# A change to a kernel

A Trainium2 kernel in raw Bass. Each change is traced through the code before it is run; then its result is given, and at the end why.

## The inputs

From the reference program:

~~~python
kernel_name = 'mk_cond_seq_d2_seqx_r4_797be2'
~~~

The reference program's inputs, by name, type and shape:

~~~text
x: float32 [8, 256, 256]
cond_256: float32 [8, 64]
fside_BxS_0: float32 [8, 256]
L0_cond_Wd: float32 [128, 256]
L0_cond_bd: float32 [128]
L0_cond_Wu: float32 [256, 128]
L0_cond_bu: float32 [256]
L0_cond_Wdd: float32 [32768, 64]
L0_cond_bdd: float32 [32768]
L0_cond_Wdu: float32 [32768, 64]
L0_cond_bdu: float32 [32768]
L1_cond_W_t1: float32 [256, 64]
L1_cond_b_t1: float32 [256]
L1_cond_W_t2: float32 [256, 256]
L1_cond_b_t2: float32 [256]
L1_cond_W_c: float32 [1536, 256]
L1_cond_b_c: float32 [1536]
L1_cond_W_qkv: float32 [768, 256]
L1_cond_b_qkv: float32 [768]
L1_cond_W_o: float32 [256, 256]
L1_cond_b_o: float32 [256]
L1_cond_W_f1: float32 [1024, 256]
L1_cond_b_f1: float32 [1024]
L1_cond_W_f2: float32 [256, 1024]
L1_cond_b_f2: float32 [256]
~~~

## The kernel

This version passes the check below. Parts that the changes do not touch are left out, as marked.

~~~python
import concourse.bass as bass
from concourse import mybir
from contextlib import ExitStack
FP32 = mybir.dt.float32
F32R = mybir.dt.float32r
ALU = mybir.AluOpType
ACT = mybir.ActivationFunctionType
AX = mybir.AxisListType
B = 8
P = 256
D = 256
BN = 128
HC = 64
NH, DH = 16, 16
F = 1024
KT = D // 128
# ... lines 17 to 20 left out
G, HALF, PP = 2, 2, 4
SET = G * HALF
STK = 3 * DH
# ... lines 24 to 31 left out
C_BC = C_EMB + KT * B
# ... lines 33 to 35 left out
T_G1, T_QB, T_KB, T_VB, T_G2, T_F1 = 0, 2, 4, 6, 8, 10
NPAR = 18
NPAR_A = 6
# ... lines 39 to 42 left out
B_Q, B_K, B_V = 1, 2, 0
M0, M1 = 3, 4
VAL = 5
X, Y = 6, 7
F1_BANKS = (Y, X, Y, X)
def build(nc, x_tok, x_feat, cols_in, hbd_in, ident_in, base_in, small_w, wc_in, wqkv_in, wf1_in, wdelta_in,
          wf2_in, wo_in, rows_in, bcrow_in, out):
    ctx = ExitStack()
    with ctx:
        def sb(name, shape, dt=FP32):
            return ctx.enter_context(nc.sbuf_tensor(name, shape, dt))
        def sem(name):
            return ctx.enter_context(nc.semaphore(name))
        wqkv = [sb(f"wqkv_{p}", [128, KT, 3 * D], F32R) for p in ("hi", "lo")]
        wo = [sb(f"wo_{p}", [128, KT, D], F32R) for p in ("hi", "lo")]
        wf1 = [sb(f"wf1_{p}", [128, KT, F], F32R) for p in ("hi", "lo")]
        wf2 = [sb(f"wf2_{p}", [128, FT, D], F32R) for p in ("hi", "lo")]
        k_stack = [sb(f"k_stack{i}", [128, PP, G, P], F32R) for i in range(2)]
        q_stack = [sb(f"q_stack{i}", [128, HALF, PP, G, P], F32R) for i in range(2)]
# ... lines 62 to 67 stand in the diff
        qk_parts = g_hi[:, :, :].rearrange("p (w h g) n -> p w h g n", w=2, h=2)
        arena = sb("arena", [128, 6656])
        wc = arena[:, 0:3072].rearrange("p (k n) -> p k n", k=KT)
        wqkv_f = arena[:, 3072:4608].rearrange("p (k n) -> p k n", k=KT)
        wt1 = arena[0:HC, 4608:4864]
        wt2 = arena[:, 4864:5376].rearrange("p (k n) -> p k n", k=KT)
        cond_t = arena[0:HC, 5376:5376 + B]
        wf1_f = ring[:, NCHUNK % RING, :].rearrange("p (k n) -> p k n", k=KT)
# ... lines 76 to 82 stand in the diff
        o_tok = tile(3072)
        a12 = [tile(3584), tile(4096)]
        v_aug = [arena[:, 4608 + i * 1024:5632 + i * 1024].rearrange("p (t h n) -> p t h n", t=TT, h=NH)
                 for i in range(2)]
        o_aug = sb("o_aug", [128, SET, P])
# ... lines 88 to 91 left out
        wd_cur = base[:, 768:1024].rearrange("p (k n) -> p k n", k=KT)
        a1bo = base[:, 0:256]
        a2bf2 = base[:, 256:512]
        h1T = [sb(f"h1T_{p}", [128, KT, P], F32R) for p in ("hi", "lo")]
        h2T = [sb(f"h2T_{p}", [128, KT, P], F32R) for p in ("hi", "lo")]
        oT = [sb(f"oT_{p}", [128, KT, P], F32R) for p in ("hi", "lo")]
# ... lines 98 to 102 left out
        par_a = sb("par_a", [128, NPAR_A])
        par_t = [sb(f"par_t{i}", [128, NPAR - NPAR_A]) for i in range(2)]
        s1 = sb("s1", [128, KT, B])
        z2 = sb("z2", [128, KT, B])
        s2 = sb("s2", [128, KT, B])
        mod = sb("mod", [128, 8, B])
        negmax = sb("negmax", [128, TT, NH])
        negmaxT = sb("negmaxT", [NH, P], F32R)
# ... lines 111 to 116 left out
        mv2 = sb("mv2", [128, TT, 2])
        ve1 = sb("ve1", [128, TT])
        ve2 = sb("ve2", [128, TT])
# ... lines 120 to 125 stand in the diff
        qk_scr = nc.dram_tensor("qk_scr", (2, 128, 3, G * P), FP32).ap()
        a_scr = nc.dram_tensor("a_scr", (B, 2 * D), FP32).ap()
# ... lines 128 to 134 stand in the diff
        (pe_cond, act_cond, dve_cond, w_hi, w_lo, init_done, pool_init, ones_set) = map(sem, (
            "pe_cond", "act_cond", "dve_cond", "w_hi", "w_lo", "init_done", "pool_init",
            "ones_set"))
        (xb_ready, wd_ready, pa_ready, pt_ready, down_done, relu_ready, up_done, x1_ready, st1_ready, rs1_ready,
         h1_ready, h1tr_done, h1T_hi, h1T_lo, q_done, q_hi, q_lo, k_done, k_hi, k_lo, v_done, v_ready) = map(sem, (
            "xb_ready", "wd_ready", "pa_ready", "pt_ready", "down_done", "relu_ready", "up_done", "x1_ready",
            "st1_ready", "rs1_ready", "h1_ready", "h1tr_done", "h1T_hi", "h1T_lo", "q_done", "q_hi", "q_lo",
            "k_done", "k_hi", "k_lo", "v_done", "v_ready"))
        (q_saved, k_saved, q_stacked, k_stacked, sm_done, sm_read, mtr_done, negmaxT_ready, m_stacked, st_done,
         exp_done, pv_done, o_copied, otr_done, rden_ready, o_ready, ontr_done, oT_hi, oT_lo, wo_done) = map(sem, (
# ... lines 145 to 147 left out
        (abias_ready, x2base_ready, a1o_ready, x2_ready, st2_ready, rs2_ready, h2_ready, x2b_ready, h2tr_done, h2T_hi,
         h2T_lo, f1_done, gelu_done, g_hi_done, g_lo_done, f2_done, a2y_ready, x3_ready, ve1_ready, ve2_ready,
         bns1_ready, bns2_ready) = map(sem, (
            "abias_ready", "x2base_ready", "a1o_ready", "x2_ready", "st2_ready", "rs2_ready", "h2_ready", "x2b_ready",
            "h2tr_done", "h2T_hi", "h2T_lo", "f1_done", "gelu_done", "g_hi_done", "g_lo_done", "f2_done",
            "a2y_ready", "x3_ready", "ve1_ready", "ve2_ready",
            "bns1_ready", "bns2_ready"))
        def nth(b, n, k):
            return b * n + k
        def real(b):
            return not isinstance(b, int) or 0 <= b < B
        def later(b, n=1):
            return not isinstance(b, int) or b >= n
# ... lines 161 to 164 left out
        def _(sp):
            def load_chunk(n):
# ... lines 167 to 170 left out
                sp.dma_start(ring[:, n % RING, 0:src.shape[1]], src).then_inc(ld_ring[n % RING], 16)
            def load_front(b, par_):
                if later(b):
                    sp.wait_ge(down_done, nth(b, 1, 0))
                sp.dma_start(xT, x_feat[bass.ds(b, 1)].rearrange("o (k p) n -> p (o k) n", p=128)).then_inc(ld_xT, 16)
                if later(b, 2):
                    sp.wait_ge(x1_saved, nth(b - 1, 16, 0))
# ... lines 178 to 180 left out
            def save_x1(b, par_):
                sp.wait_ge(x1_ready, nth(b, 1, 1))
                sp.dma_start(x1_scr[bass.ds(b, 1)].rearrange("o (t p) n -> p (o t) n", p=128), x_in[par_])\
                  .then_inc(x1_saved, 16)
            def store(b, par_):
                sp.wait_ge(x3_ready, nth(b, 1, 1))
                sp.dma_start(out[bass.ds(b, 1)].rearrange("o (t p) n -> p (o t) n", p=128), x2[par_])\
                  .then_inc(stored, 16)
            def load_residual(b, par_):
                if later(b, 2):
                    sp.wait_ge(stored, nth(b - 1, 16, 0))
                if not real(b + 2):
                    sp.wait_ge(x1_saved, nth(b, 16, 16))
                sp.dma_start(x2[par_], x1_scr[bass.ds(b, 1)].rearrange("o (t p) n -> p (o t) n", p=128))\
                  .then_inc(ld_x2, 16)
                sp.dma_start(a12[par_].rearrange("p t n -> p (t n)"),
                             a_scr[bass.ds(b, 1), :].to_broadcast([128, 2 * D])).then_inc(ld_a12, 16)
            def save_qk(b, w, hi, lo, saved, stacked):
# ... lines 199 to 201 left out
                sp.wait_ge(hi, nth(b, 1, 1))
                sp.dma_start(qk_scr[w, :, first:second + 1:second - first],
                             qk_parts[:, w, 0].rearrange("p g n -> p (g n)").unsqueeze(1)
                             .to_broadcast([128, 2, G * P]).bitcast(FP32)).then_inc(saved, 16)
                sp.wait_ge(lo, nth(b, 1, 1))
                sp.dma_start(qk_scr[w, :, last], qk_parts[:, w, 1].rearrange("p g n -> p (g n)").bitcast(FP32))\
                  .then_inc(saved, 16)
            def stack(b, w, dst, saved, done):
                sp.wait_ge(saved, nth(b, 32, 32))
                for half in range(HALF):
                    at = half * STK
                    to = dst[at:at + STK, half] if w == 0 else dst[at:at + STK]
                    for part in range(3):
                        sp.dma_start(to[part * DH:(part + 1) * DH].rearrange("d j g n -> d j (g n)").bitcast(FP32),
                                     qk_scr[w, half * 64:half * 64 + 64, part].rearrange("(j d) n -> d j n", d=DH))\
                          .then_inc(done, 16)
            def phase1(i, par_):
                if real(i + 2):
                    load_front(i + 2, par_)
                if real(i + 1):
                    save_qk(i + 1, 0, q_hi, q_lo, q_saved, q_stacked)
                if real(i):
                    sp.wait_ge(negmaxT_ready, nth(i, 1, 1))
                    sp.dma_start(q_stack[par_][MROW:MROW + 1].rearrange("o a j g n -> o (a j g) n").bitcast(FP32),
                                 negmaxT[:, :].bitcast(FP32)).then_inc(m_stacked, 16)
                if real(i + 1):
                    save_qk(i + 1, 1, k_hi, k_lo, k_saved, k_stacked)
                    stack(i + 1, 0, q_stack[1 - par_], q_saved, q_stacked)
                    stack(i + 1, 1, k_stack[1 - par_], k_saved, k_stacked)
            def phase2(i, par_):
                if real(i - 2):
                    store(i - 2, par_)
                if real(i):
                    load_residual(i, par_)
                if real(i + 2):
                    save_x1(i + 2, par_)
# ... lines 238 to 250 left out
            sp.dma_start(rows[:, :, :], rows_in).then_inc(ld_rows, 16)
# ... lines 252 to 260 left out
            sp.wait_ge(dve_cond, 3)
            sp.dma_start(a_scr, a_sb[:, :]).then_inc(a_saved, 16)
            save_x1(0, 0)
# ... lines 264 to 270 stand in the diff
            save_qk(1, 0, q_hi, q_lo, q_saved, q_stacked)
            save_qk(1, 1, k_hi, k_lo, k_saved, k_stacked)
            stack(1, 0, q_stack[1], q_saved, q_stacked)
# ... lines 274 to 279 left out
            phase2(0, 0)
            phase1(1, 1)
            phase2(1, 1)
            with sp.Fori(2, B - 3, 2) as j:
                for u in range(2):
                    phase1(j + u, u)
                    phase2(j + u, u)
            for i in range(B - 2, B + 2):
                phase1(i, i % 2)
                phase2(i, i % 2)
            sp.wait_ge(stored, 16 * B)
        @block.gpsimd
        def _(pool):
            def rstd(b, st_ready, mv, ve, ve_ready, rs, rs_ready):
                pool.wait_ge(st_ready, nth(b, 1, 1))
                pool.tensor_tensor(ve[:, :], mv[:, :, 1], eps[:, :], ALU.add).then_inc(ve_ready, 1)
                pool.wait_ge(ve_ready, nth(b, 1, 1))
                pool.tensor_tensor(rs[:, :], ve[:, :], neghalf[:, :], ALU.pow).then_inc(rs_ready, 1)
            def biased(b, par_):
                pool.wait_ge(ld_x, nth(b, 16, 16))
                pool.tensor_tensor(x_in[par_], x_in[par_], one(rows[:, 0, :]), ALU.add).then_inc(xb_ready, 1)
            def rstd_front(b):
                rstd(b, st1_ready, mv1, ve1, ve1_ready, rs1, rs1_ready)
            def residual(b, par_):
                if later(b):
                    pool.wait_ge(x2b_ready, nth(b, 1, 0))
                pool.wait_ge(ld_a12, nth(b, 16, 16))
                pool.tensor_tensor(a1bo, a12[par_][:, 0, :], rows[:, 1, :], ALU.mult).then_inc(abias_ready, 1)
                pool.tensor_tensor(a2bf2, a12[par_][:, 1, :], rows[:, 2, :], ALU.mult).then_inc(abias_ready, 1)
                pool.wait_ge(ld_x2, nth(b, 16, 16))
                pool.wait_ge(abias_ready, nth(b, 2, 1))
                pool.tensor_tensor(x2[par_], x2[par_], one(a1bo), ALU.add).then_inc(x2base_ready, 1)
            def residual_end(b, par_):
                rstd(b, st2_ready, mv2, ve2, ve2_ready, rs2, rs2_ready)
# ... lines 314 to 345 stand in the diff
                act.wait_ge(down_done, nth(b, 1, 1))
                if isinstance(b, int) and b == 1:
                    act.wait_ge(up_done, 1)
                act.activation(downT, PS[:, at, 0:P], ACT.Relu, bias=cols[:, C_BD:C_BD + 1]).then_inc(relu_ready, 1)
            def tiles(out, at, func, column=None, scale=False):
                for f in range(KT):
                    kw = {} if column is None else {"scale" if scale else "bias": column(f)}
                    last = act.activation(out[:, f, :], PS[:, at, f * P:(f + 1) * P], func, **kw)
                return last
# ... lines 355 to 365 stand in the diff
                    act.wait_ge(q_saved, nth(b, 32, 0))
                tiles(qk_parts[:, 0, 0], B_Q, ACT.Identity, lambda f: par_a[:, T_QB + f:T_QB + f + 1]).then_inc(q_hi, 1)
            def k_high(b):
                act.wait_ge(k_done, nth(b, 1, 1))
                if later(b):
                    act.wait_ge(k_saved, nth(b, 32, 0))
                tiles(qk_parts[:, 1, 0], B_K, ACT.Identity, lambda f: par_a[:, T_KB + f:T_KB + f + 1]).then_inc(k_hi, 1)
            def copy_v(b, par_):
                act.wait_ge(v_done, nth(b, 1, 1))
                for t in range(TT):
                    last = act.activation(v_aug[par_][:, t, :, 0:DH],
                                          PS[:, B_V, t * D:(t + 1) * D].rearrange("p (h n) -> p h n", n=DH), ACT.Copy)
                last.then_inc(v_ready, 1)
            def copy_negmax(i):
                act.wait_ge(mtr_done, nth(i, 1, 1))
                if later(i):
                    act.wait_ge(m_stacked, nth(i, 16, 0))
                act.activation(negmaxT[:, :], PS[0:NH, X, 0:P], ACT.Copy).then_inc(negmaxT_ready, 1)
            def copy_o(i, pair_):
# ... lines 385 to 390 stand in the diff
                    q_high(b)
                if real(a):
                    copy_o(a, 1)
                if real(i):
                    copy_negmax(i)
# ... lines 396 to 401 stand in the diff
                    tiles(oT[0], M0, ACT.Identity, lambda f: par_t[1 - par_][:, f:f + 1]).then_inc(oT_hi, 1)
                if real(c):
                    for m in range(4):
                        act.wait_ge(f1_done, nth(c, 4, m + 1))
                        for f in range(2):
                            col = T_F1 - NPAR_A + 2 * m + f
# ... lines 408 to 413 stand in the diff
                    if real(a):
                        h2T_high(a, 1 - par_)
                    return
                if real(c):
                    act.wait_ge(g_lo_done, nth(c, 4, 4))
                for n in range(ST_STEPS):
                    s, j = n // SET_STEPS, n % SET_STEPS
                    act.wait_ge(st_done, nth(i, ST_STEPS, n + 1))
                    if s >= 2 and j == 0:
                        act.wait_ge(pv_done, nth(i, SET, s - 1))
                    act.activation(probs[s % 2][:, j].rearrange("p t q -> p (t q)"), bank(n % S_BANKS), ACT.Exp,
                                   scale=DH ** -0.5).then_inc(exp_done, 1)
                    if n == 0 and real(i + 2):
                        relu(i + 2, X)
                    if n == 3 and real(a):
                        h2T_high(a, 1 - par_)
                    if n == 11:
                        copy_o(i, 0)
                    if n == 12 and real(i + 2):
                        h1T_high(i + 2, X)
            def copy_delta(n):
# ... lines 435 to 437 left out
                act.activation(dtmp[:, n % 2, :], bank(n % 2), ACT.Copy).then_inc(delta_copied, 1)
            def weights_high(n, w):
                act.wait_ge(ld_ring[n % RING], 16 * (n // RING + 1))
                size = w[0].shape[1] * w[0].shape[2]
                act.activation(w[0][:, :, :].rearrange("p k n -> p (k n)"), ring[:, n % RING, 0:size], ACT.Copy)\
# ... lines 443 to 445 left out
            for f in range(KT):
                last = act.activation(s1[:, f, :], PS[:, M1, f * B:(f + 1) * B], ACT.Silu,
# ... lines 448 to 454 left out
            act.activation(wqkv[0][:, :, :], wqkv_f, ACT.Copy).then_inc(w_hi, 1)
            for n in range(2, NCHUNK // 2):
                copy_delta(n)
                if n == 5:
                    relu(0, X)
            relu(1, Y)
            h1T_high(0, X)
# ... lines 462 to 464 left out
            h1T_high(1, Y)
            weights_high(NCHUNK, wf1)
            q_high(1)
            k_high(1)
            copy_v(1, 1)
# ... lines 470 to 475 stand in the diff
            phase2(1, 1)
            with act.Fori(2, B - 3, 2) as j:
                for u in range(2):
                    phase1(j + u, u)
                    phase2(j + u, u)
            for i in range(B - 2, B + 2):
                phase1(i, i % 2)
                phase2(i, i % 2)
        @block.vector
        def _(dve):
            def cut(lo, x, hi):
                return dve.tensor_tensor(lo, x, hi.bitcast(FP32), ALU.subtract)
            def stats(b, x, ready, bn, bn_ready, mv, st_ready):
                dve.wait_ge(ready, nth(b, 1, 1))
# ... lines 490 to 497 left out
            def normalise(b, h, x, mv, rs, rs_ready, h_ready):
                dve.wait_ge(rs_ready, nth(b, 1, 1))
                for t in range(TT):
                    last = dve.tensor_scalar(h[:, t, :], x[:, t, :], mv[:, t, 0:1], rs[:, t:t + 1],
                                             ALU.subtract, ALU.mult)
                last.then_inc(h_ready, 1)
            def low_part(b, hi_ready, lo_ready, lo, hi, at, column, op):
                dve.wait_ge(hi_ready, nth(b, 1, 1))
                for f in range(KT):
                    last = dve.scalar_tensor_tensor(lo[:, f, :], PS[:, at, f * P:(f + 1) * P], column(f),
                                                    hi[:, f, :].bitcast(FP32), op, ALU.subtract)
                last.then_inc(lo_ready, 1)
            def adapter_down(b):
                if later(b):
                    dve.wait_ge(down_done, nth(b, 1, 0))
                dve.tensor_copy(wd_cur, w_ad[:, bass.ds(b, 1), 0:D].rearrange("p o (k n) -> p (o k) n", k=KT))\
                   .then_inc(wd_ready, 1)
            def parameters_a(b):
                if later(b):
                    dve.wait_ge(k_hi, nth(b, 1, 0))
                    dve.wait_ge(k_lo, nth(b, 1, 0))
                dve.tensor_copy(par_a[:, :], par[:, bass.ds(b, 1), 0:NPAR_A].rearrange("p o n -> p (o n)"))\
                   .then_inc(pa_ready, 1)
            def x1_stats(b, par_, at):
                dve.wait_ge(up_done, nth(b, 1, 1))
                dve.wait_ge(xb_ready, nth(b, 1, 1))
                dve.tensor_tensor(x_in[par_], bank(at).rearrange("p (t n) -> p t n", t=TT), x_in[par_], ALU.add)\
                   .then_inc(x1_ready, 1)
                stats(b, x_in[par_], x1_ready, bn1, bns1_ready, mv1, st1_ready)
            def norm1(b, par_):
# ... lines 528 to 538 stand in the diff
            def k_low(b):
                low_part(b, k_hi, k_lo, qk_parts[:, 1, 1], qk_parts[:, 1, 0], B_K,
                         lambda f: par_a[:, T_KB + f:T_KB + f + 1], ALU.add)
            def o_divided(a, par_):
                dve.wait_ge(otr_done, nth(a, 1, 1))
                o4 = PS[:, M0:M0 + 2, :].rearrange("p t (h n) -> p t h n", n=32)
                dve.reciprocal(rden[:, :, :], o4[:, :, :, DH]).then_inc(rden_ready, 1)
                dve.wait_ge(rden_ready, nth(a, 1, 1))
                for t in range(TT):
                    last = dve.tensor_tensor(o_tok[:, t, :].rearrange("p (h n) -> p h n", n=DH), o4[:, t, :, 0:DH],
                                             rden[:, t, :].unsqueeze(2).to_broadcast([128, NH, DH]), ALU.mult)
                last.then_inc(o_ready, 1)
            def residual(a, par_):
                dve.wait_ge(wo_done, nth(a, 1, 1))
                dve.wait_ge(x2base_ready, nth(a, 1, 1))
                dve.tensor_tensor(h2, bank(M1).rearrange("p (t n) -> p t n", t=TT), one(a12[par_][:, 0, :]), ALU.mult)\
                   .then_inc(a1o_ready, 1)
                dve.wait_ge(a1o_ready, nth(a, 1, 1))
                dve.tensor_tensor(x2[par_], x2[par_], h2, ALU.add).then_inc(x2_ready, 1)
            def gelu_cut(c, m):
                dve.wait_ge(gelu_done, nth(c, 4, m + 1))
                two = slice(2 * m, 2 * m + 2)
                dve.tensor_copy(g_hi[:, two, :], gelu_f[:, two, :]).then_inc(g_hi_done, 1)
                dve.wait_ge(g_hi_done, nth(c, 4, m + 1))
# ... lines 563 to 573 stand in the diff
                    q_low(b)
                if real(a):
                    if later(a, 2):
# ... lines 577 to 586 stand in the diff
                        dve.wait_ge(q_saved, nth(b, 32, 32))
                    gelu_cut(c, 0)
                if real(a):
                    residual(a, 1 - par_)
                if real(c):
                    gelu_cut(c, 1)
                if real(a):
                    stats(a, x2[1 - par_], x2_ready, bn2, bns2_ready, mv2, st2_ready)
                if real(c):
                    if real(b):
                        dve.wait_ge(k_saved, nth(b, 32, 32))
                    gelu_cut(c, 2)
                if real(a):
                    normalise(a, h2, x2[1 - par_], mv2, rs2, rs2_ready, h2_ready)
                if real(c):
                    gelu_cut(c, 3)
                if real(i + 2):
                    adapter_down(i + 2)
                    parameters_a(i + 2)
            def row_max(b, n):
                s, t, j = n // 4, n // 2 % 2, 2 * (n % 2)
                g, half = s // HALF, s % HALF
                at = half * PP * G + j * G + g
                dve.wait_ge(sm_done, nth(b, SM_STEPS, n + 1))
                dve.tensor_reduce(negmax[:, t, at:at + G + 1:G], bank(M0 + n % 2).rearrange("p (j n) -> p j n", j=2),
                                  AX.X, ALU.max, negate=True).then_inc(sm_read, 1)
            def phase2(i, par_):
                a, c = i - 1, i - 2
                if real(c):
                    mlp_end(c, par_)
                for n in range(SM_STEPS):
                    if real(i + 1):
# ... lines 619 to 630 stand in the diff
            dve.wait_ge(pe_cond, 2)
            for f in range(KT):
                last = dve.scalar_tensor_tensor(z2[:, f, :], PS[:, VAL, f * B:(f + 1) * B], cols[:, C_BT2 + f:C_BT2 + f + 1],
                                                cols[:, C_EMB + f * B:C_EMB + (f + 1) * B], ALU.add, ALU.add)
            last.then_inc(dve_cond, 1)
            def add_delta(n):
                w = n // 4
                if n == 0:
                    dve.scalar_tensor_tensor(base[:, 0:512], base[:, 512:1024], DELTA_SCALE, base[:, 0:512],
                                             ALU.mult, ALU.add).then_inc(init_done, 1)
# ... lines 641 to 643 left out
                dve.scalar_tensor_tensor(w_ad[:, :, c0:c0 + 64].rearrange("p b c -> p c b"),
                                         bank(2 + n % 2).rearrange("p (c b) -> p c b", b=B), DELTA_SCALE,
                                         base[:, c0:c0 + 64].unsqueeze(2).to_broadcast([128, 64, B]),
                                         ALU.mult, ALU.add).then_inc(delta_ready, 1)
            def weights_low(n, w):
                size = w[0].shape[1] * w[0].shape[2]
                dve.wait_ge(w_hi, 2 + n - NCHUNK)
                cut(w[1][:, :, :].rearrange("p k n -> p (k n)"), ring[:, n % RING, 0:size],
# ... lines 652 to 654 left out
            dve.tensor_tensor(mod[:, :, :], PS[:, M1, 0:8 * B].rearrange("p (c b) -> p c b", b=B),
                              cols[:, C_BC:C_BC + 8 * B].rearrange("p (c b) -> p c b", b=B), ALU.add).then_inc(dve_cond, 1)
            dve.wait_ge(pe_cond, 4)
            dve.wait_ge(ld_wc, 32)
            dve.tensor_tensor(a_sb[:, :], PS[0:B, VAL, :], a_sb[:, :], ALU.add).then_inc(dve_cond, 1)
            add_delta(1)
            dve.wait_ge(w_hi, 1)
            cut(wqkv[1][:, :, :], wqkv_f, wqkv[0][:, :, :]).then_inc(w_lo, 1)
            dve.wait_ge(dve_cond, 2)
            dve.tensor_copy(par[:, :, T_G1:T_G1 + 2].rearrange("p b c -> p c b"), mod[:, 0:2, :])
            dve.tensor_copy(par[:, :, T_G2:T_G2 + 2].rearrange("p b c -> p c b"), mod[:, 4:6, :])
            dve.wait_ge(pe_cond, 5)
            dve.tensor_tensor(par[:, :, T_QB:T_QB + 6].rearrange("p b c -> p c b"),
                              PS[:, M1, 0:6 * B].rearrange("p (c b) -> p c b", b=B),
                              cols[:, C_BQKV:C_BQKV + 6 * B].rearrange("p (c b) -> p c b", b=B), ALU.add).then_inc(dve_cond, 1)
# ... lines 670 to 679 left out
                add_delta(n)
                if n == 6:
                    adapter_down(1)
# ... lines 683 to 694 stand in the diff
            dve.wait_ge(pe_cond, 6)
            dve.tensor_tensor(par[:, :, T_F1:T_F1 + FT].rearrange("p b c -> p c b"),
                              PS[:, VAL, 0:FT * B].rearrange("p (c b) -> p c b", b=B),
                              cols[:, C_BF1:C_BF1 + FT * B].rearrange("p (c b) -> p c b", b=B), ALU.add).then_inc(dve_cond, 1)
# ... lines 699 to 705 left out
            phase2(0, 0)
            phase1(1, 1)
            phase2(1, 1)
            with dve.Fori(2, B - 3, 2) as j:
                for u in range(2):
                    phase1(j + u, u)
                    phase2(j + u, u)
            for i in range(B - 2, B + 2):
                phase1(i, i % 2)
                phase2(i, i % 2)
        @block.tensor
        def _(pe):
            def three(out, terms, first=True, last=True, **kw):
                n = len(terms)
                for i, (lhs, rhs) in enumerate(terms):
                    for a, c in ((0, 0), (0, 1), (1, 0)):
                        m = pe.matmul(out, lhs[a], rhs[c], start=first and i == 0 and a == c == 0,
                                      stop=last and i == n - 1 and a == 1, **kw)
                return m
            def pair(x, *at):
                return [p[at] for p in x]
            full = slice(None)
            def down(b, at):
                pe.wait_ge(ld_xT, nth(b, 16, 16))
                pe.wait_ge(wd_ready, nth(b, 1, 1))
                for k in range(KT):
                    m = pe.matmul(PS[:, at, 0:P], wd_cur[:, k, :], xT[:, k, :], start=k == 0, stop=k == KT - 1)
                m.then_inc(down_done, 1)
            def up(b, at):
                pe.wait_ge(relu_ready, nth(b, 1, 1))
                for t in range(TT):
                    m = pe.matmul(PS[:, at, t * D:(t + 1) * D], downT[:, t * 128:(t + 1) * 128],
                                  w_ad[:, bass.ds(b, 1), D:2 * D].rearrange("p o n -> p (o n)"), start=True, stop=True)
                m.then_inc(up_done, 1)
            def transpose4(out, x):
                for f in range(KT):
                    for t in range(TT):
                        m = pe.transpose(out[:, f * P + t * 128:f * P + (t + 1) * 128], x[:, t, f * 128:(f + 1) * 128],
                                         ident[:, :])
                return m
            def h1_transpose(b, at):
                pe.wait_ge(h1_ready, nth(b, 1, 1))
                transpose4(bank(at), h1).then_inc(h1tr_done, 1)
# ... lines 749 to 760 stand in the diff
                    m = three(PS[:, B_V, t * D:(t + 1) * D],
                              [(pair(h1T, full, k, c), pair(wqkv, full, k, slice(2 * D, 3 * D))) for k in range(KT)])
                m.then_inc(v_done, 1)
            def negmax_transpose(i):
                pe.wait_ge(sm_read, nth(i, SM_STEPS, SM_STEPS))
                for t in range(TT):
                    m = pe.transpose(PS[0:NH, X, t * 128:(t + 1) * 128], negmax[:, t, :], ident[:, :])
                m.then_inc(mtr_done, 1)
            def o_transpose(a):
                pe.wait_ge(o_copied, nth(a, 2, 2))
                for t in range(TT):
                    for s in range(SET):
                        m = pe.transpose(PS[:, M0 + t, s * 128:(s + 1) * 128], o_aug[:, s, t * 128:(t + 1) * 128],
                                         ident[:, :])
                m.then_inc(otr_done, 1)
            def o_back(a):
                pe.wait_ge(o_ready, nth(a, 1, 1))
                transpose4(bank(M0), o_tok).then_inc(ontr_done, 1)
            def project_o(a):
                pe.wait_ge(oT_hi, nth(a, 1, 1))
                pe.wait_ge(oT_lo, nth(a, 1, 1))
                for t in range(TT):
                    c = slice(t * 128, (t + 1) * 128)
                    m = three(PS[:, M1, t * D:(t + 1) * D],
                              [(pair(oT, full, k, c), pair(wo, full, k, full)) for k in range(KT)])
                m.then_inc(wo_done, 1)
            def mlp_in(c, m4):
                if m4 == 0:
                    pe.wait_ge(h2T_hi, nth(c, 1, 1))
                    pe.wait_ge(h2T_lo, nth(c, 1, 1))
                elif m4 >= 2:
                    pe.wait_ge(gelu_done, nth(c, 4, m4 - 1))
                for f in range(2):
                    col = slice((2 * m4 + f) * 128, (2 * m4 + f + 1) * 128)
                    m = three(PS[:, F1_BANKS[m4], f * P:(f + 1) * P],
                              [(pair(wf1, full, k, col), pair(h2T, full, k, full)) for k in range(KT)])
                m.then_inc(f1_done, 1)
            def mlp_out(c):
                for k in range(FT):
                    if k % 2 == 0:
                        pe.wait_ge(g_lo_done, nth(c, 4, k // 2 + 1))
                    for t in range(TT):
                        col = slice(t * 128, (t + 1) * 128)
                        m = three(PS[:, VAL, t * D:(t + 1) * D],
                                  [(pair((g_hi, g_lo), full, k, col), pair(wf2, full, k, full))],
                                  first=k == 0 and t == 0, last=k == FT - 1, skip_group_check=True)
                m.then_inc(f2_done, 1)
            def max_step(b, par_, n):
# ... lines 809 to 813 left out
                if n == 1 and later(b, 2):
# ... lines 815 to 817 left out
                for p in range(2):
                    m = pe.matmul(PS[:, M0 + n % 2, p * P:(p + 1) * P],
# ... lines 820 to 822 left out
            def score_step(b, par_, n):
# ... lines 824 to 827 left out
                for t in range(TT):
                    m = pe.matmul(PS[:, n % S_BANKS, t * P:(t + 1) * P],
# ... lines 830 to 832 left out
            def values(b, par_, s, t):
# ... lines 834 to 837 left out
                for j in range(PP):
                    m = pe.matmul(PS[32 * j:32 * j + 32, VAL, s % 2 * P:(s % 2 + 1) * P],
# ... lines 840 to 843 left out
            def phase1(i, par_):
                b, a, c = i + 1, i - 1, i - 2
                if real(b):
# ... lines 847 to 868 stand in the diff
                    mlp_in(c, 1)
                if real(a):
                    project_o(a)
                if real(c):
                    mlp_in(c, 2)
                    mlp_in(c, 3)
                    mlp_out(c)
            def phase2(i, par_):
                a, c = i - 1, i - 2
                if not real(i):
                    if real(a):
                        h2_transpose(a)
                        pe.wait_ge(a2y_ready, nth(c, 1, 1))
                    return
                if real(i + 1):
                    pe.wait_ge(q_lo, nth(i + 1, 1, 1))
                    pe.wait_ge(k_lo, nth(i + 1, 1, 1))
                    pe.wait_ge(v_ready, nth(i + 1, 1, 1))
                pe.wait_ge(m_stacked, nth(i, 16, 16))
                for n in range(ST_STEPS):
                    score_step(i, par_, n)
                    if n == 0 and real(i + 2):
                        down(i + 2, X)
                    if real(i + 1):
                        max_step(i + 1, 1 - par_, n)
                    if n == 2 and real(a):
                        h2_transpose(a)
                    if n == 3 and real(i + 2):
                        up(i + 2, X)
                    if n == 9 and real(i + 2):
                        h1_transpose(i + 2, X)
                    s, t = (n - 5) // SET_STEPS, (n - 5) % SET_STEPS
                    if n >= 5 and t < TT:
                        if n == 5 and real(c):
                            pe.wait_ge(a2y_ready, nth(c, 1, 1))
                        values(i, par_, s, t)
            def delta_chunk(n):
# ... lines 906 to 910 left out
                for k in range(KH):
                    for j in range(2):
                        at = 32 * (2 * half + j)
# ... lines 914 to 924 left out
            def columns(at, tiles, w, x):
                for c in range(tiles):
                    for k in range(KT):
                        m = pe.matmul(PS[:, at, c * B:(c + 1) * B], w[:, k, c * 128:(c + 1) * 128],
                                      x[:, k, :], start=k == 0, stop=k == KT - 1)
# ... lines 930 to 932 left out
            for f in range(KT):
                m = pe.matmul(PS[:, M1, f * B:(f + 1) * B], wt1[:, f * 128:(f + 1) * 128], cond_t, start=True, stop=True)
# ... lines 935 to 937 left out
            columns(VAL, KT, wt2, s1).then_inc(pe_cond, 1)
# ... lines 939 to 944 left out
            for k in range(KT):
                m = pe.matmul(PS[0:B, VAL, :], s2[:, k, :], wc[:, k, 4 * D:6 * D], start=k == 0, stop=k == KT - 1)
# ... lines 947 to 954 left out
            for n in range(3, NCHUNK // 2):
# ... lines 956 to 958 left out
                if n == 5:
                    down(0, X)
                if n == 7:
                    down(1, Y)
            delta_transpose(NCHUNK // 2 - 1)
            pe.wait_ge(delta_ready, NCHUNK // 2)
            up(0, X)
            up(1, Y)
            h1_transpose(0, X)
# ... lines 968 to 975 stand in the diff
            pe.wait_ge(dve_cond, 3)
            columns(VAL, 8, wf1_f, mod[:, 6:8, :]).then_inc(pe_cond, 1)
            pe.wait_ge(h1T_hi, 2)
            pe.wait_ge(h1T_lo, 2)
# ... lines 980 to 987 stand in the diff
            negmax_transpose(0)
            pe.wait_ge(ones_set, 2)
            pe.wait_ge(dve_cond, 5)
            phase2(0, 0)
            pe.wait_ge(w_lo, 4)
            phase1(1, 1)
            phase2(1, 1)
            with pe.Fori(2, B - 3, 2) as j:
                for u in range(2):
                    phase1(j + u, u)
                    phase2(j + u, u)
            for i in range(B - 2, B + 2):
                phase1(i, i % 2)
                phase2(i, i % 2)
# ... lines 1002 to 1051 left out
~~~

## The check

Each version is built for the chip and then run in the instruction-level simulator with its race detector on. The run must end, and the outputs must be finite and agree with the reference within bounds. A version can fail by a data race, a semaphore race, a deadlock, NaN or inf, wrong values, a read of memory that it has not written, or a refusal by the build. The simulator fills memory that was never written with NaN and refuses most reads of bytes that still belong to an earlier tile.

## Change 1, to the kernel above

~~~diff
--- before.py
+++ after.py
@@ -62,6 +62,7 @@
         ring = sb("ring", [128, RING, CHUNK])
         probs = [ring[:, i, :].rearrange("p (j t q) -> p j t q", j=PP, t=TT) for i in range(2)]
         gelu_f = ring[:, 0, :].rearrange("p (f n) -> p f n", f=FT)
+        a2y, h2T_f = [ring[:, 2, i * 512:(i + 1) * 512].rearrange("p (k n) -> p k n", k=KT) for i in (2, 3)]
         x2 = [ring[:, 2, i * 512:(i + 1) * 512].rearrange("p (t n) -> p t n", t=TT) for i in range(2)]
         g_hi = sb("g_hi", [128, FT, P], F32R)
         g_lo = sb("g_lo", [128, FT, P], F32R)
@@ -76,7 +77,7 @@
         def tile(at):
             return arena[:, at:at + 512].rearrange("p (t n) -> p t n", t=2)
         x_in = [tile(0), tile(512)]
-        a2y = tile(1024)
+        h1T_f = tile(1024)
         xT = tile(1536)
         h1 = tile(2048)
         h2 = tile(2560)
@@ -120,6 +121,7 @@
         rs1 = sb("rs1", [128, TT])
         rs2 = sb("rs2", [128, TT])
         a_sb = sb("a_sb", [B, 2 * D])
+        scrap = sb("scrap", [128, 2])
         PS = ctx.enter_context(nc.psum_tensor("PS", [128, 8, 512], FP32))
         def bank(n):
             return PS[:, n, :]
@@ -128,7 +130,8 @@
         x1_scr = nc.dram_tensor("x1_scr", (B, P, D), FP32).ap()
         (ld_const, ld_small, ld_wc, ld_wqkv, ld_wf1, ld_x, ld_xT, ld_a12, stored, a_saved) = map(sem, (
             "ld_const", "ld_small", "ld_wc", "ld_wqkv", "ld_wf1", "ld_x", "ld_xT", "ld_a12", "stored", "a_saved"))
-        ld_rows, ld_x2, x1_saved = map(sem, ("ld_rows", "ld_x2", "x1_saved"))
+        (ld_rows, ld_x2, x1_saved, h1T_f_ready, h2T_f_ready) = map(sem, (
+            "ld_rows", "ld_x2", "x1_saved", "h1T_f_ready", "h2T_f_ready"))
         ld_ring = [sem(f"ld_ring{i}") for i in range(RING)]
         (delta_done, delta_copied, deltaT_done, delta_ready) = map(sem, (
             "delta_done", "delta_copied", "deltaT_done", "delta_ready"))
@@ -264,7 +267,7 @@
             save_x1(1, 1)
             save_qk(0, 0, q_hi, q_lo, q_saved, q_stacked)
             save_qk(0, 1, k_hi, k_lo, k_saved, k_stacked)
-            sp.wait_ge(pool_init, 4)
+            sp.wait_ge(pool_init, 5)
             stack(0, 0, q_stack[0], q_saved, q_stacked)
             stack(0, 1, k_stack[0], k_saved, k_stacked)
             load_front(2, 0)
@@ -314,32 +317,52 @@
                 pool.wait_ge(h2_ready, nth(b, 1, 1))
                 pool.wait_ge(abias_ready, nth(b, 2, 2))
                 pool.tensor_tensor(x2[par_], x2[par_], one(a2bf2), ALU.add).then_inc(x2b_ready, 1)
-            def phases(i, par_):
+            def mlp_end(c, par_):
+                pool.wait_ge(a2y_ready, nth(c, 1, 1))
+                pool.wait_ge(x2b_ready, nth(c, 1, 1))
+                pool.tensor_tensor(x2[par_], x2[par_], a2y, ALU.add).then_inc(x3_ready, 1)
+            def low(b, lo, whole, hi, ready, lo_ready):
+                pool.wait_ge(ready, nth(b, 1, 1))
+                pool.tensor_tensor(lo[:, :, :], whole, hi[:, :, :].bitcast(FP32), ALU.subtract).then_inc(lo_ready, 1)
+            def phase1(i, par_):
                 if real(i - 1):
                     residual(i - 1, 1 - par_)
                 if real(i + 2):
                     biased(i + 2, par_)
                 if real(i - 1):
                     residual_end(i - 1, 1 - par_)
+            def phase2(i, par_):
+                if real(i - 2):
+                    mlp_end(i - 2, par_)
+                if real(i - 1):
+                    low(i - 1, h2T[1], h2T_f, h2T[0], h2T_f_ready, h2T_lo)
                 if real(i + 2):
                     rstd_front(i + 2)
+                    low(i + 2, h1T[1], h1T_f, h1T[0], h1T_f_ready, h1T_lo)
             pool.memset(neghalf[:, :], -0.5).then_inc(pool_init, 1)
+            pool.memset(scrap[:, :], 0.0).then_inc(pool_init, 1)
             pool.memset(eps[:, :], EPS).then_inc(pool_init, 1)
             for i in range(2):
                 pool.memset(q_stack[i][:, :, :, :, :].bitcast(FP32), 0.0).then_inc(pool_init, 1)
             pool.wait_ge(ld_rows, 16)
-            pool.wait_ge(pool_init, 4)
+            pool.wait_ge(pool_init, 5)
             biased(0, 0)
             biased(1, 1)
             rstd_front(0)
             rstd_front(1)
-            phases(0, 0)
-            phases(1, 1)
+            low(0, h1T[1], h1T_f, h1T[0], h1T_f_ready, h1T_lo)
+            low(1, h1T[1], h1T_f, h1T[0], h1T_f_ready, h1T_lo)
+            biased(2, 0)
+            phase2(0, 0)
+            phase1(1, 1)
+            phase2(1, 1)
             with pool.Fori(2, B - 3, 2) as j:
                 for u in range(2):
-                    phases(j + u, u)
-            for i in range(B - 2, B + 1):
-                phases(i, i % 2)
+                    phase1(j + u, u)
+                    phase2(j + u, u)
+            for i in range(B - 2, B + 2):
+                phase1(i, i % 2)
+                phase2(i, i % 2)
         @block.scalar
         def _(act):
             def relu(b, at):
@@ -355,11 +378,13 @@
             def h1T_high(b, at):
                 act.wait_ge(h1tr_done, nth(b, 1, 1))
                 act.wait_ge(pa_ready, nth(b, 1, 1))
-                tiles(h1T[0], at, ACT.Copy, lambda f: par_a[:, T_G1 + f:T_G1 + f + 1], scale=True).then_inc(h1T_hi, 1)
+                for out_, done in ((h1T[0], h1T_hi), (h1T_f, h1T_f_ready)):
+                    tiles(out_, at, ACT.Copy, lambda f: par_a[:, T_G1 + f:T_G1 + f + 1], scale=True).then_inc(done, 1)
             def h2T_high(b, par_):
                 act.wait_ge(h2tr_done, nth(b, 1, 1))
-                tiles(h2T[0], Y, ACT.Copy, lambda f: par_t[par_][:, T_G2 - NPAR_A + f:T_G2 - NPAR_A + f + 1],
-                      scale=True).then_inc(h2T_hi, 1)
+                for out_, done in ((h2T[0], h2T_hi), (h2T_f, h2T_f_ready)):
+                    tiles(out_, Y, ACT.Copy, lambda f: par_t[par_][:, T_G2 - NPAR_A + f:T_G2 - NPAR_A + f + 1],
+                          scale=True).then_inc(done, 1)
             def q_high(b):
                 act.wait_ge(q_done, nth(b, 1, 1))
                 if later(b):
@@ -385,6 +410,8 @@
                 act.wait_ge(pv_done, nth(i, SET, 2 * pair_ + 2))
                 act.activation(o_aug[:, 2 * pair_:2 * pair_ + 2, :].rearrange("p s n -> p (s n)"), bank(VAL), ACT.Copy)\
                    .then_inc(o_copied, 1)
+            def table(func):
+                act.activation(scrap[:, 1:2], scrap[:, 0:1], func)
             def phase1(i, par_):
                 b, a, c = i + 1, i - 1, i - 2
                 if real(b):
@@ -396,6 +423,8 @@
                 if real(b):
                     k_high(b)
                     copy_v(b, 1 - par_)
+                if real(c):
+                    table(ACT.Gelu_apprx_tanh)
                 if real(a):
                     act.wait_ge(ontr_done, nth(a, 1, 1))
                     act.wait_ge(pt_ready, nth(a, 1, 1))
@@ -408,6 +437,8 @@
                             last = act.activation(gelu_f[:, 2 * m + f, :], PS[:, F1_BANKS[m], f * P:(f + 1) * P],
                                                   ACT.Gelu_apprx_tanh, bias=par_t[par_][:, col:col + 1])
                         last.then_inc(gelu_done, 1)
+                    if real(i):
+                        table(ACT.Exp)
             def phase2(i, par_):
                 a, c = i - 1, i - 2
                 if not real(i):
@@ -470,6 +501,7 @@
             weights_high(NCHUNK + 1, wf2)
             weights_high(NCHUNK + 2, wo)
             copy_negmax(0)
+            act.wait_ge(pool_init, 5)
             act.wait_ge(w_lo, 4)
             phase2(0, 0)
             phase1(1, 1)
@@ -528,11 +560,6 @@
                 if later(b):
                     dve.wait_ge(h1tr_done, nth(b, 1, 0))
                 normalise(b, h1, x_in[par_], mv1, rs1, rs1_ready, h1_ready)
-            def h1T_low(b, at):
-                low_part(b, h1T_hi, h1T_lo, h1T[1], h1T[0], at, lambda f: par_a[:, T_G1 + f:T_G1 + f + 1], ALU.mult)
-            def h2T_low(b, par_):
-                low_part(b, h2T_hi, h2T_lo, h2T[1], h2T[0], Y,
-                         lambda f: par_t[par_][:, T_G2 - NPAR_A + f:T_G2 - NPAR_A + f + 1], ALU.mult)
             def q_low(b):
                 low_part(b, q_hi, q_lo, qk_parts[:, 0, 1], qk_parts[:, 0, 0], B_Q,
                          lambda f: par_a[:, T_QB + f:T_QB + f + 1], ALU.add)
@@ -563,11 +590,10 @@
                 cut(g_lo[:, two, :], gelu_f[:, two, :], g_hi[:, two, :]).then_inc(g_lo_done, 1)
             def mlp_end(c, par_):
                 dve.wait_ge(f2_done, nth(c, 1, 1))
+                if later(c):
+                    dve.wait_ge(x3_ready, nth(c, 1, 0))
                 dve.tensor_tensor(a2y, bank(VAL).rearrange("p (t n) -> p t n", t=TT), one(a12[par_][:, 1, :]), ALU.mult)\
                    .then_inc(a2y_ready, 1)
-                dve.wait_ge(a2y_ready, nth(c, 1, 1))
-                dve.wait_ge(x2b_ready, nth(c, 1, 1))
-                dve.tensor_tensor(x2[par_], x2[par_], a2y, ALU.add).then_inc(x3_ready, 1)
             def phase1(i, par_):
                 b, a, c = i + 1, i - 1, i - 2
                 if real(b):
@@ -577,10 +603,11 @@
                         dve.wait_ge(gelu_done, nth(a - 1, 4, 0))
                     dve.tensor_copy(par_t[1 - par_][:, :], par[:, bass.ds(a, 1), NPAR_A:NPAR].rearrange("p o n -> p (o n)"))\
                        .then_inc(pt_ready, 1)
+                if real(a):
+                    o_divided(a, 1 - par_)
                 if real(b):
                     k_low(b)
                 if real(a):
-                    o_divided(a, 1 - par_)
                     low_part(a, oT_hi, oT_lo, oT[1], oT[0], M0, lambda f: par_t[1 - par_][:, f:f + 1], ALU.add)
                 if real(c):
                     if real(b):
@@ -619,12 +646,8 @@
                         row_max(i + 1, n)
                     if n == 4 and real(i + 2):
                         x1_stats(i + 2, par_, X)
-                    if n == 5 and real(a):
-                        h2T_low(a, 1 - par_)
                     if n == 6 and real(i + 2):
                         norm1(i + 2, par_)
-                    if n == 12 and real(i + 2):
-                        h1T_low(i + 2, X)
             for i in range(2):
                 dve.memset(k_stack[i][MROW:MROW + 1].bitcast(FP32), 1.0).then_inc(ones_set, 1)
             dve.wait_ge(ld_const, 16 * 4)
@@ -683,12 +706,10 @@
             x1_stats(0, 0, X)
             norm1(0, 0)
             x1_stats(1, 1, Y)
-            h1T_low(0, X)
             norm1(1, 1)
             q_low(0)
             k_low(0)
             parameters_a(1)
-            h1T_low(1, Y)
             weights_low(NCHUNK, wf1)
             q_low(1)
             k_low(1)
@@ -749,12 +770,18 @@
             def h2_transpose(a):
                 pe.wait_ge(h2_ready, nth(a, 1, 1))
                 transpose4(bank(Y), h2).then_inc(h2tr_done, 1)
-            def project_qk(w, at, done):
-                for g in range(G):
-                    c = slice((w * G + g) * 128, (w * G + g + 1) * 128)
-                    m = three(PS[:, at, g * P:(g + 1) * P],
-                              [(pair(wqkv, full, k, c), pair(h1T, full, k, full)) for k in range(KT)])
-                m.then_inc(done, 1)
+            def project_tile(w, at, g):
+                c = slice((w * G + g) * 128, (w * G + g + 1) * 128)
+                return three(PS[:, at, g * P:(g + 1) * P],
+                             [(pair(wqkv, full, k, c), pair(h1T, full, k, full)) for k in range(KT)])
+            def project_q():
+                project_tile(0, B_Q, 0)
+                project_tile(0, B_Q, 1).then_inc(q_done, 1)
+            def project_k(between=None):
+                project_tile(1, B_K, 0)
+                if between is not None:
+                    o_transpose(between)
+                project_tile(1, B_K, 1).then_inc(k_done, 1)
             def project_v():
                 for t in range(TT):
                     c = slice(t * 128, (t + 1) * 128)
@@ -847,22 +874,21 @@
                     pe.wait_ge(h1T_hi, nth(b, 1, 1))
                     pe.wait_ge(h1T_lo, nth(b, 1, 1))
                     pe.wait_ge(exp_done, nth(a, ST_STEPS, ST_STEPS - 2))
-                    project_qk(0, B_Q, q_done)
+                    project_q()
                 if real(a):
                     values(a, 1 - par_, SET - 1, 0)
                     values(a, 1 - par_, SET - 1, 1)
                 if real(i):
                     negmax_transpose(i)
                 if real(b):
-                    project_qk(1, B_K, k_done)
+                    project_k(between=a)
+                    project_v()
+                elif real(a):
+                    o_transpose(a)
                 if real(a):
-                    o_transpose(a)
-                if real(b):
-                    project_v()
+                    o_back(a)
                 if real(c):
                     mlp_in(c, 0)
-                if real(a):
-                    o_back(a)
                 if real(c):
                     if real(i):
                         pe.wait_ge(negmaxT_ready, nth(i, 1, 1))
@@ -968,8 +994,8 @@
             pe.wait_ge(h1T_hi, 1)
             pe.wait_ge(h1T_lo, 1)
             pe.wait_ge(w_lo, 1)
-            project_qk(0, B_Q, q_done)
-            project_qk(1, B_K, k_done)
+            project_q()
+            project_k()
             project_v()
             h1_transpose(1, Y)
             pe.wait_ge(ld_ring[NCHUNK % RING], 16 * (NCHUNK // RING + 1))
@@ -980,8 +1006,8 @@
             pe.wait_ge(q_lo, 1)
             pe.wait_ge(k_lo, 1)
             pe.wait_ge(v_ready, 1)
-            project_qk(0, B_Q, q_done)
-            project_qk(1, B_K, k_done)
+            project_q()
+            project_k()
             project_v()
             for n in range(SM_STEPS):
                 max_step(0, 0, n)
~~~

### Trace

1. Hunks in order.
- Ring: `a2y` and `h2T_f` become columns 1024:1536 and 1536:2048 of ring slot 2.
- Arena: tile(1024) becomes `h1T_f`.
- New `scrap` [128,2], `h1T_f_ready`, `h2T_f_ready`.
- SP: `pool_init` wait 4→5.
- Pool: gains `mlp_end`, `low`, a scrap memset and a phase1/phase2 split.
- ACT: writes `h1T_f`/`h2T_f` by second reads of bank X/Y; adds `table()` and a `pool_init` wait.
- DVE: loses `h1T_low`, `h2T_low` and the x3 add; `o_divided` moves before `k_low`.
- PE: `o_transpose` goes between the two K tiles; `o_back` goes before `mlp_in(c, 0)`.

2. Bounds and first contents of the ring pieces. `gelu_f` takes all of a slot as FT*P = 8*256 = 2048 columns, so 1536:2048 fits. `x2` holds 0:1024, `gelu_f` slot 0, `probs` slots 0 and 1, so nothing overlaps the two new pieces at run time. Weight chunks used slot 2 earlier. The first `h2T_f` write is `h2T_high(0)` in ACT phase2(1), after `act.wait_ge(w_lo, 4)`, so every cut of a weight has read its chunk. The `wf1_f` matmuls precede `h2_transpose(0)` on PE, whose `h2tr_done` ACT awaits; the Trainium skill states that matmuls complete in program order. `a2y` is first written at c=0, later still.

3. `h1T_f` at arena 1024:1536 lies on `wc`, k=0, columns 4D:6D. That is read by the `PS[0:B, VAL, :]` matmuls for `pe_cond` 4. `h1T_high(0, X)` waits `h1tr_done` 1, raised by a later PE instruction. No other tile covers these columns: `x_in` ends at 1024 and `xT` begins at 1536.

4. `pool_init`: neghalf, scrap, eps and two `q_stack` memsets make 5 increments. SP, Pool and ACT wait for 5. The count agrees.

5. Does ACT overwrite `h1T_f` while Pool still subtracts? Prologue: Pool `low(0)` raises `h1T_lo` to 1; PE waits `h1T_lo` 1, projects, then does `h1_transpose(1, Y)`; ACT `h1T_high(1)` needs `h1tr_done` 2. Middle, i=3: PE phase1(3) waits `h1T_lo` 5 for b=4, and `h1_transpose(5, X)` comes in phase2(3). The overwrite of `h1T_f`, `h1T[0]` and `h1T[1]` for batch 5 therefore follows both Pool's reads and the projections. Last: i=5 produces batch 7; i=6 has no i+2. Pool also reads `h1T[0]`, written earlier in the same strict-FIFO ACT queue than the `h1T_f_ready` increment. Closed.

6. Same for `h2T_f`: Pool `low(a)` raises `h2T_lo`; `mlp_in(c, 0)` waits it in the next phase1, and the next `h2_transpose` follows on PE. At i=8, ACT runs `h2T_high(7)` before its return and Pool runs `low(7)`; at i=9 PE consumes it.

7. PSUM: ACT now reads X or Y a second time after raising `h1T_hi`/`h2T_hi`. Could PE write the bank in between? Skill warning: two engines on one bank and quadrant collide. PE's next X write is `negmax_transpose(i)` in phase1, behind `pe.wait_ge(h1T_lo, ...)`; `h1T_lo` follows `h1T_f_ready`, hence both reads. Y's next write is `mlp_in(c, 0)`, behind `h2T_lo`. In the prologue X is held until `h1T_lo` 1 and Y until `h1T_lo` 2. No collision.

8. Scale columns read by ACT. `par_a` is rewritten for b+1 only after `k_hi` and `k_lo` of b, which follow the projections and so `h1T_lo`. `par_t` is rewritten for batch a after `gelu_done` 4(a-1), covering batch a-2 on the same buffer; its GELU needs `f1_done`, which follows `h2T_lo`. Closed.

9. Waits lost with `h2T_low`/`h1T_low`. DVE `residual(a)` rewrites `h2`, formerly behind `h2T_hi` of a-1, thus after PE's transpose had read `h2`. It still waits `wo_done(a)`, from `project_o(a)`, which PE issues after `h2_transpose(a-1)`. `h1` keeps `h1tr_done` in `norm1`.

10. `a2y` handover. DVE waits `x3_ready` ≥ c before writing (c=0 is trivial, c=3 needs 3, c=7 needs 7). Pool waits `a2y_ready` c+1 and `x2b_ready` c+1, adds, and raises `x3_ready` to c+1. SP `store` waits c+1. `a12` and `x2` are reloaded only after `stored` covers batch b-2, which follows the Pool add and so DVE's read. PE's `a2y_ready` wait before reusing VAL still has its DVE increment. The Pool self-dependency through `x2` has an explicit semaphore.

11. Pool legality: all operands of `low` and `mlp_end` lie in SBUF with shape [128,2,256]; none is PSUM, which the skill forbids to GPSIMD. The F32R output form matches what `cut` forms on DVE; the Trainium skill does not say whether GPSIMD differs.

12. `table()`: column 0 comes from Pool's memset behind `pool_init` 5. Column 1 is written repeatedly without an increment. Are those writes ordered? Gelu warm-up, then gelu m=0 raises `gelu_done`; `mlp_in(c, 2)` waits it; its `f1_done` is awaited by ACT before gelu m=2, before `table(ACT.Exp)`. From Exp to the next Gelu, the `exp_done`/`st_done` exchange intervenes. Nothing reads column 1 and exp(0)=1 is finite. Growth is 8 bytes.

13. Deadlock over Pool's order, i=3. `mlp_end(1)` needs DVE at phase2 start, after PE `mlp_out(1)`. `low(2)` needs ACT after exp 3, after PE's transpose at n=2. `rstd_front(5)` needs `x1_stats` at DVE n=4, after `up` at n=3; DVE waits for rs1 only at n=6. Last, `low(5)` needs ACT n=12, after PE n=9, after `norm1`. Everything points backward. In the prologue `low(0)` stands behind `rstd_front(1)`, which needs `x1_stats(1, 1, Y)`; that needs `up(1, Y)`, which PE issues before `h1_transpose(0, X)`, and DVE reaches it before `q_low(0)`. `biased(2, 0)` needs SP's `load_front(2, 0)`, after batch 0 stacking, which needs only `low(0)`'s results. SP's omitted waits there are unchanged.

14. PE order, i=1: a=0, so `project_k(between=0)` is real; i=7 takes the `elif`. `o_transpose` waits `o_copied`; ACT `copy_o(a, 1)` precedes `k_high`, and its `pv_done` comes from `values` already issued. M0/M1 are free since `negmax_transpose(i)` waited all `sm_read`; at i=8 no new row maxima exist, and DVE's read of M1 in `residual` of batch 6 precedes the `h2_ready` that PE waited for in `h2_transpose` of batch 6. The second K tile's start clears bank 2's bits, but tile 0's group is already complete, so no partial sum is lost. DVE `o_divided` waits `otr_done`, available before `k_done`, and then `k_low`. `o_back` waits `o_ready`, which needs only `q_low`, `pt_ready`'s copy (`gelu_done` of c-1) and `otr_done`. `copy_v`, ahead of ACT's `ontr_done` wait, has `v_done` issued before `o_back`. No cycle.

15. Arithmetic: the low parts remain scaled fp32 minus rounded high, as before, so values should agree. The riskiest new access is ACT's second read of X after `h1T_hi` is raised; it is closed by `pe.wait_ge(h1T_lo, nth(b, 1, 1))`, whose increment follows that read. What remains is the unseen space total and any omitted wait. No fault follows from the printed lines; the forecast is a pass.

Verdict before the run: it passes the check (chance of passing: 86 in 100).

### Result

The version passed the check.

## Why change 1 passed

A near version failed with a data race:

~~~text
RaceCondition: Single-core race (core 0)
WRITE(ring) without proper synchronization with prior op WRITE(ring) that updates ld_ring2 to 96, but this WRITE only waited on ld_ring2 >= 80. The prior op is SDMA packets on HWDGE queue of SP (qSPDynamicHW) engines 0,1,2,3,4,5,6,7,8,9,10,11,12,13,14,15 (#30 on engine 0).
Prior Instruction I-99 :  SP DMACopy wait:S[delta_done]>=15 out=[dt.float32@ring_set+4096:[[6144, 128], [1, 2048]]] in=[dt.float32@wf2_in_set:[[2048, 128], [1, 2048]]] queue=qSPDynamicHW mode=Copy oob_is_err=True cce_op=AluOpType.bypass single_packet=False ant_dge_precooked=True  update:S[ld_ring2]+=16
[cut]
~~~

From that version to this one:

~~~diff
--- before.py
+++ after.py
@@ -63,5 +63,5 @@
         probs = [ring[:, i, :].rearrange("p (j t q) -> p j t q", j=PP, t=TT) for i in range(2)]
         gelu_f = ring[:, 0, :].rearrange("p (f n) -> p f n", f=FT)
-        h1T_f, h2T_f = [ring[:, 2, i * 512:(i + 1) * 512].rearrange("p (k n) -> p k n", k=KT) for i in (2, 3)]
+        a2y, h2T_f = [ring[:, 2, i * 512:(i + 1) * 512].rearrange("p (k n) -> p k n", k=KT) for i in (2, 3)]
         x2 = [ring[:, 2, i * 512:(i + 1) * 512].rearrange("p (t n) -> p t n", t=TT) for i in range(2)]
         g_hi = sb("g_hi", [128, FT, P], F32R)
@@ -78,5 +78,5 @@
             return arena[:, at:at + 512].rearrange("p (t n) -> p t n", t=2)
         x_in = [tile(0), tile(512)]
-        a2y = tile(1024)
+        h1T_f = tile(1024)
         xT = tile(1536)
         h1 = tile(2048)
~~~

The change adds `h1T_f`, which is written in the prologue: `h1T_high(0, X)` and `h1T_high(1, Y)` both stand before `weights_high(NCHUNK + 1, wf2)`. The easiest mistake was to place it where a weight load may still land. `h1T_f = tile(1024)` avoids that. Those columns held `wc`, columns 4D:6D of k=0, last read by the matmuls into `PS[0:B, VAL, :]`; PE issues `h1_transpose(0, X)` later, and ACT waits `h1tr_done`.

The near version put `h1T_f` in `ring[:, 2, ...]`, columns 1024:1536. Its message names the SP DMA of `wf2_in_set` into `ring_set+4096`, slot 2 at 2048 columns a slot, raising `ld_ring2` to 96; the later write had waited only for 80. The second writer is cut from the message: likely ACT's `h1T_high(0, X)`, because ACT's wait for 96 comes afterwards, in `weights_high(NCHUNK + 1, wf2)`.

`a2y` can take that place: its first write is DVE's `mlp_end` for batch 0, in phase2(2), after the weight cuts on DVE. `h2T_f` stays in slot 2, first written after `act.wait_ge(w_lo, 4)`. The rule, from the message: a write that follows a DMA into the same bytes must be ordered after that DMA's completion, as by a wait for its full count.

On a chip. No chip run of this version is shown, and a pass in the simulator leaves that open.

The trace in hindsight. The forecast was right. Steps 2 and 3 decided it: they place the first writes of `h2T_f` and `a2y` after the weight cuts, and `h1T_f` on dead `wc` columns.

Step 13 is false in "which needs only `low(0)`'s results": `load_front(2, 0)` also follows `save_x1(1, 1)`, so `x1_ready` 2, the wait for `pool_init` 5, and its own waits `down_done` 2, `x1_saved` 16 and `h1_ready` 1. None depends on a later Pool step, so its conclusion stands.

Step 11 left the F32R output of a Pool subtract open; the pass settles it for the build and simulator only. Step 2 rests on left-out lines for the `w_lo` increments, and step 15 left the space total and omitted waits open; this build and run settle those.

To carry over. When a new scratch buffer is laid over a staging ring, compare its first prologue write with the last load into that slot, and check that the writer is ordered after that load's completion, as by a wait for its full semaphore count, and after the last read of the loaded data. A buffer first used in the steady loop can fit where a prologue buffer cannot.
